# A change to a kernel

A Trainium2 kernel in raw Bass. Each change is traced through the code before it is run; then its result is given, and at the end why.

## The inputs

The reference program's inputs, by name, type and shape:

~~~text
L0_attn_x: float32 [16, 256, 128]
L0_attn_Wq: float32 [128, 128]
L0_attn_Wk: float32 [128, 128]
L0_attn_Wv: float32 [128, 128]
L0_attn_Wp: float32 [128, 128]
L0_attn_bp: float32 [128]
L0_attn_conv_w: float32 [128, 3]
L0_attn_conv_b: float32 [128]
L0_ffn_router_w: float32 [128, 8]
L0_ffn_router_b: float32 [8]
L0_ffn_gate_w: float32 [8, 128, 344]
L0_ffn_up_w: float32 [8, 128, 344]
L0_ffn_down_w: float32 [8, 344, 128]
L0_ffn_sh_gate_w: float32 [128, 344]
L0_ffn_sh_up_w: float32 [128, 344]
L0_ffn_sh_down_w: float32 [344, 128]
~~~

## The kernel

This version passes the check below. Parts that the changes do not touch are left out, as marked.

~~~python
from contextlib import ExitStack
import numpy as np
import concourse.bass as bass
from concourse import mybir
F32 = mybir.dt.float32
F32R = mybir.dt.float32r
I32 = mybir.dt.int32
ALU = mybir.AluOpType
ACT = mybir.ActivationFunctionType
AX = mybir.AxisListType
P = 128
BY_ACT = [0, 1, 4, 5]
NORM_VAR = [3, 11]
class Turn:
    def __init__(self, n, k, r, least):
        self.n, self.k, self.r, self.least = n, k, r, least
    def past(self, depth):
        if isinstance(self.n, int):
            return self.n >= depth
        assert self.least >= depth
        return True
def pipeline(eng, total, lag, ring, step, after={}, loop=True, peeled=1, first=0):
    def at(s, r, k, least):
        def turn(d):
            if isinstance(s, int):
                n = s - d
                return Turn(n, n % ring, n // ring, n) if 0 <= n < total else None
            return Turn(s - d, (k - d) % ring, r + (k - d) // ring, least - d)
        return turn
    def alone(steps):
        for s in steps:
            step(at(s, 0, s % ring, s))
            if s in after:
                after[s]()
    alone(range(first, peeled * ring if loop else total))
    if loop:
        with eng.Fori(peeled, total // ring) as r:
            for k in range(ring):
                step(at(r * ring + k, r, k, peeled * ring + k))
        if total - 1 in after:
            after[total - 1]()
    alone(range(total, total + lag))
def item(n, ring):
    return Turn(n, n % ring, n // ring, n)
def single(n, d, ring):
    return lambda at: item(n, ring) if at == d else None
def known(t, n):
    return isinstance(t.n, int) and t.n == n
# ... lines 49 to 57 left out
def build(nc, x, wqT, wkvT, wpT, bp, conv_w, conv_b, router_w, router_b,
          gate_w, up_w, down_w, sh_gate_w, sh_up_w, sh_down_w, out, slots, pair_out):
    B, S, D = x.shape
    NT = B * S // P
    G = 4
    NG = NT // G
    GT = G * P
# ... lines 65 to 68 left out
    E, _, F = gate_w.shape
    FC = [P, P, F - 2 * P]
    NC = len(FC)
    TILES = NT * 2 + E
# ... lines 73 to 79 left out
    with ExitStack() as ctx:
        def sb(name, shape, dt=F32):
            return ctx.enter_context(nc.sbuf_tensor(name, shape, dt))
        def sem(name):
            return ctx.enter_context(nc.semaphore(name))
        acc = sb("acc", [P, NT, D])
        rec = sb("rec", [P, NT, REC])
        xT = sb("xT", [P, NT * P])
# ... lines 88 to 91 left out
        work = sb("work", [P, 7368])
# ... lines 93 to 95 left out
        before = sb("before", [P, P])
# ... lines 97 to 110 left out
        tile_ends = sb("tile_ends", [P, 2, TILES])
        tile_expert = sb("tile_expert", [P, TILES], I32)
        slot_lo = sb("slot_lo", [P, NT], I32)
        slot_hi = sb("slot_hi", [P, NT], I32)
        tile_no = sb("tile_no", [P, TILES])
        mv = sb("mv", [P, NT, 2])
        small = sb("small", [P, 16, NT])
# ... lines 118 to 122 left out
        def area(base):
            at = [0]
            def take(*shape):
                n = int(np.prod(shape))
                v = base[:, at[0]:at[0] + n]
                at[0] += n
                if len(shape) == 2:
                    return v.rearrange("p (a b) -> p a b", a=shape[0])
                return v
            return take
        take = area(work)
# ... lines 134 to 141 stand in the diff
        kvm = take(2 * BG, D + HEADS)
        attn = take(G, D)
        atT = take(2, GT)
        take = area(work[:, routing_at:])
        L = take(NT, E)
        L2 = take(NT, E)
        tmp = take(NT, E)
        ex = take(NT, E)
        take = area(atT[:, :, :].rearrange("p a b -> p (a b)"))
        second = take(NT, E)
        upto = take(E, NT)
        chosen = take(NT, E)
        first = take(NT, E)
# ... lines 155 to 164 stand in the diff
        y_half = take(2, D)
        y_buf = take(4, D)
        xs = stage[:, :, :].rearrange("p a b -> p (a b)")[:, 0:8 * REC].rearrange("p (t w) -> p t w", w=REC)
        take = area(split)
        xh_s = take(2, GT)
        xl_s = take(2, GT)
        hh_s = take(2 * NC, GT)
        hl_s = take(2 * NC, GT)
        xh_e, xl_e = split_x[:, 0:2, :], split_x[:, 2:4, :]
        take = area(split)
        hh_e = take(2, FP)
        hl_e = take(2, FP)
        def w_gu(e, part, which):
            a = part * GU + which * F
            return W[:, e, a:a + F]
        def w_down(e):
            return W[:, e, 2 * GU:WCOLS].rearrange("p (c w) -> p c w", c=NC)
        PS = ctx.enter_context(nc.psum_tensor("PS", [P, 8, 512], F32))
        y_psum = PS[:, 6:8, :].rearrange("p b (t w) -> p (b t) w", w=2 * P)
        kv_psum = PS[:, 1:3, :].rearrange("p b (t w) -> p (b t) w", w=2 * D)
        consts_in = sem("consts_in")
        x_in = [sem(f"x_in{j}") for j in range(NG)]
# ... lines 187 to 194 left out
        w_split = sem("w_split")
# ... lines 196 to 200 left out
        xT_out = sem("xT_out")
# ... lines 202 to 204 left out
        shifted = sem("shifted")
        exp_ready = sem("exp_ready")
        chosen_ready = sem("chosen_ready")
        counts_mm = sem("counts_mm")
        counts_read = sem("counts_read")
# ... lines 210 to 221 left out
        state_mm = sem("state_mm")
        kvm_ready = sem("kvm_ready")
        num_mm = sem("num_mm")
        num_step = sem("num_step")
        attn_ready = sem("attn_ready")
        atT_mm = sem("atT_mm")
        loc_act = sem("loc_act")
# ... lines 229 to 232 left out
        proj_added = sem("proj_added")
        sh_xh = sem("sh_xh")
        sh_xl = sem("sh_xl")
        sh_gu_mm = sem("sh_gu_mm")
        sh_silu = sem("sh_silu")
        sh_h = sem("sh_h")
        sh_hh = sem("sh_hh")
        sh_hl = sem("sh_hl")
        sh_y_mm = sem("sh_y_mm")
        sh_y_act = sem("sh_y_act")
        sh_step = sem("sh_step")
        sh_added = sem("sh_added")
        h_clear = sem("h_clear")
# ... lines 246 to 275 left out
        def _(sp):
            for g in range(NG):
                sp.dma_start(acc[:, G * g:G * g + G, :], x_rows[:, G * g:G * g + G, :]).then_inc(x_in[g], 16)
# ... lines 279 to 283 left out
            def load_weights(gate, up, down, k):
                sp.dma_start(stage[:, k, 0:F], gate).then_inc(stage_in[k], 16)
                sp.dma_start(stage[:, k, F:GU], up).then_inc(stage_in[k], 16)
                d = stage[:, k, GU:].rearrange("p (c w) -> p c w", c=NC)
                sp.dma_start(d[:, 0:2, :], down[0:2 * P, :].rearrange("(c p) w -> p c w", p=P)).then_inc(stage_in[k], 16)
                sp.dma_start(d[0:FC[2], 2, :], down[2 * P:F, :]).then_inc(stage_in[k], 16)
# ... lines 290 to 300 left out
            for e in range(1, E):
                sp.wait_ge(w_split, e)
# ... lines 303 to 305 left out
            sp.wait_ge(w_split, E + 1)
            sp.wait_ge(spread, 16 * 2 * NT)
            def xs_load(turn):
# ... lines 309 to 314 left out
                sp.dma_start(xs[:, 4 * t.k:4 * t.k + 4, :],
                             slot_rows[:, bass.ds(t.n * 4, 4), :]).then_inc(xs_in[t.k], 16)
            pipeline(sp, TILES // 4, 0, 2, xs_load)
            for j in range(4):
                sp.wait_ge(y_sent[j], 16 * TILES // 4)
# ... lines 320 to 326 left out
            for j in range(4):
                sp.wait_ge(fin_ready, j + 1)
                sp.dma_start(out_rows[:, j * Q:(j + 1) * Q, :], acc[:, j * Q:(j + 1) * Q, :]).then_inc(stored, 16)
            sp.wait_ge(stored, 64)
        @block.gpsimd
        def _(pool):
# ... lines 333 to 363 left out
            for n in range(E + 1):
                if n == 4:
                    pool.wait_ge(consts_in, 16 * N_CONST)
                    pool.wait_ge(xn_ready, NG)
                    pool.tensor_tensor(acc[:, :, :], acc[:, :, :], bpb[:, :].unsqueeze(1).to_broadcast([P, NT, D]),
                                       ALU.add).then_inc(bias_added, 1)
# ... lines 370 to 372 left out
                if n in BY_ACT:
                    pool.wait_ge(w_high_act, BY_ACT.index(n) + 1)
# ... lines 375 to 380 left out
                pool.tensor_tensor(d[:, :, P:2 * P], d_in, d[:, :, 0:P].bitcast(F32), ALU.subtract).then_inc(w_split, 1)
# ... lines 382 to 427 left out
        def _(pe):
            pe.wait_ge(masks_ready, 1)
            pe.wait_ge(consts_in, 16 * N_CONST)
            def norm_step(turn):
                if t := turn(0):
                    pe.wait_ge(xn_ready, t.n + 1)
                    if t.past(2):
                        pe.wait_ge(xT_out, t.n - 1)
# ... lines 436 to 438 left out
                if t := turn(1):
                    pe.wait_ge(xT_out, t.n + 1)
                    for j in range(t.n * G, t.n * G + G):
                        m = nc.tensor.matmul(PS[:, 4, j * E:(j + 1) * E], xT[:, j * P:(j + 1) * P], router_sb[:, :],
                                             start=True, stop=True)
                    m.then_inc(logits_mm, 1)
            pipeline(pe, NG, 1, 2, norm_step, loop=False)
            def count_tokens():
                pe.wait_ge(chosen_ready, 1)
                m = chosen.rearrange("p t e -> p (t e)")
                nc.tensor.matmul(PS[:, 6, 0:NT * E], before[:, :], m, start=True, stop=True)
                nc.tensor.matmul(PS[:, 6, NT * E:2 * NT * E], ones[:, :], m, start=True, stop=True).then_inc(counts_mm, 1)
# ... lines 451 to 455 left out
            def shared_gate_up(t, chunks):
                pe.wait_ge(sh_xl, t.n + 1)
                for c in chunks:
                    if t.past(1):
                        pe.wait_ge(sh_h, (t.n - 1) * NC + c + 1)
                    for which in range(2):
                        a = which * F + c * P
                        m = products(PS[0:FC[c], NC * which + c, :],
# ... lines 464 to 473 stand in the diff
                    if t.past(1):
                        pe.wait_ge(q_ready, t.n)
                    nc.tensor.matmul(PS[:, 0, :], wq_sb[:, :], xr[:, t.k, :], start=True, stop=True).then_inc(q_mm, 1)
                if t := turn(1):
                    pe.wait_ge(k_ready, t.n + 1)
                    pe.wait_ge(v_act, t.n + 1)
                    if t.past(1):
                        pe.wait_ge(kvm_ready, t.n)
                    for j in range(G):
                        b, i = j // TB, j % TB
                        m = nc.tensor.matmul(PS[:, 3, b * (D + 1):(b + 1) * (D + 1)], kb[:, t.k * G + j, :],
                                             vb[:, t.k * G + j, :], start=(i == 0), stop=(i == TB - 1))
                    m.then_inc(state_mm, 1)
                if t := turn(0):
                    for j in range(G):
                        m = nc.tensor.matmul(PS[:, 1 + j // 2, (j % 2) * 2 * D:(j % 2 + 1) * 2 * D],
                                             xr[:, t.k, j * P:(j + 1) * P], wkv_sb[:, :], start=True, stop=True)
                    m.then_inc(kv_mm, 1)
                if t := turn(2):
# ... lines 493 to 503 stand in the diff
                    if t.past(1):
                        pe.wait_ge(attn_ready, t.n)
                    for j in range(G):
                        w = D + HEADS
                        m = nc.tensor.matmul(PS[:, 4 + j // 2, (j % 2) * w:(j % 2 + 1) * w],
                                             qT[:, t.k, j * P:(j + 1) * P], kvm[:, t.k * BG + j // TB, :],
                                             start=True, stop=True)
                    m.then_inc(num_mm, 1)
                if t := turn(2):
                    pe.wait_ge(at_ready, t.n + 1)
                    if t.past(1):
                        pe.wait_ge(proj_added, t.n)
                    for j in range(G):
# ... lines 517 to 525 stand in the diff
                if y := turn(2):
# ... lines 527 to 534 stand in the diff
                    m.then_inc(sh_y_mm, 1)
            def down(out_ap, wd, hidden):
                for c in range(NC):
                    nc.tensor.matmul(out_ap, hidden(c, 0), wd[0:FC[c], c, :], start=(c == 0), stop=False)
                    m = nc.tensor.matmul(out_ap[:, 0:D], hidden(c, 1), wd[0:FC[c], c, 0:P],
                                         start=False, stop=(c == NC - 1))
                return m
            def experts_of(first):
                return list(nc.values_load_multi_w_load_instructions(
                    tile_expert[0:1, bass.ds(first, 4)], engines=(mybir.EngineType.PE,), min_val=0, max_val=E - 1,
                    skip_runtime_bounds_check_because="a count of seven comparisons")[1])
            experts = {}
            def expert_step(turn):
                if t := turn(1):
                    if t.k == 7:
                        experts.update(enumerate(experts_of(t.n - 3), 4))
                    if t.k % 4 == 0:
                        experts.update(enumerate(experts_of(t.n), t.k))
                if t := turn(0):
                    pe.wait_ge(xs_in[t.k // 4], 16 * (t.r + 1))
                    if t.past(1):
                        pe.wait_ge(ex_xl, t.n)
                    nc.tensor.transpose(PS[:, 4, 0:P], xs[:, t.k, ROW],
                                        ident[:, :]).then_inc(ex_xT_mm, 1)
                if t := turn(1):
                    w = W[:, bass.ds(experts[t.k], 1), 0:2 * GU].rearrange("p e w -> p (e w)")
                    pe.wait_ge(ex_xl, t.n + 1)
                    if t.past(2):
                        pe.wait_ge(ex_h, t.n - 1)
                    p = t.k % 2
                    g, u = PS[:, p, 0:F], PS[:, 2 + p, 0:F]
                    nc.tensor.matmul(g, xh_e[:, p, :], w[:, 0:F], start=True, stop=False)
                    nc.tensor.matmul(g, xh_e[:, p, :], w[:, GU:GU + F], start=False, stop=False)
                    nc.tensor.matmul(u, xh_e[:, p, :], w[:, F:GU], start=True, stop=False)
                    nc.tensor.matmul(u, xh_e[:, p, :], w[:, GU + F:2 * GU], start=False, stop=False)
                    nc.tensor.matmul(g, xl_e[:, p, :], w[:, 0:F], start=False, stop=True)
                    nc.tensor.matmul(u, xl_e[:, p, :], w[:, F:GU], start=False, stop=True).then_inc(ex_gu_mm, 1)
                if t := turn(2):
                    pe.wait_ge(ex_h, t.n + 1)
# ... lines 574 to 580 stand in the diff
                    m.then_inc(ex_hT_mm, 1)
                if t := turn(3):
                    wd = W[:, bass.ds(experts[t.k], 1), 2 * GU:WCOLS].rearrange("p e (c w) -> p (e c) w", c=NC)
                    pe.wait_ge(ex_hl, t.n + 1)
                    if t.past(1):
                        pe.wait_ge(ex_y, t.n)
# ... lines 587 to 600 stand in the diff
            def high_parts(turns):
                for n in turns:
                    act.wait_ge(stage_in[n % 2], 64 * (n // 2 + 1))
                    e = (n - 1) % (E + 1)
                    nc.scalar.copy(W[:, e, 0:GU], stage[:, n % 2, 0:GU])
                    nc.scalar.copy(w_down(e)[:, :, 0:P],
                                   stage[:, n % 2, GU:].rearrange("p (c w) -> p c w", c=NC)).then_inc(w_high_act, 1)
            def root(h):
# ... lines 609 to 629 stand in the diff
                if t := turn(1):
                    act.wait_ge(q_mm, t.n + 1)
                    if t.past(2):
                        act.wait_ge(num_mm, t.n - 1)
                    nc.scalar.activation(qT[:, t.k, :], PS[:, 0, :], ACT.Relu, scale=-1.0).then_inc(act_step, 1)
                    act.wait_ge(act_step, 2 * t.n + 1)
                    nc.scalar.activation(qT[:, t.k, :], qT[:, t.k, :], ACT.Exp, scale=-1.0).then_inc(q_act, 1)
                    act.wait_ge(kv_mm, t.n + 1)
                    if t.past(2):
                        act.wait_ge(state_mm, t.n - 1)
                    kk = kb[:, t.k * G:(t.k + 1) * G, :]
                    nc.scalar.activation(kk, kv_psum[:, :, 0:D], ACT.Relu, scale=-1.0).then_inc(act_step, 1)
                    nc.scalar.copy(vb[:, t.k * G:(t.k + 1) * G, 0:D], kv_psum[:, :, D:2 * D]).then_inc(v_act, 1)
                    act.wait_ge(act_step, 2 * t.n + 2)
                    nc.scalar.activation(kk, kk, ACT.Exp, scale=-1.0).then_inc(k_act, 1)
                if t := turn(1):
# ... lines 646 to 660 stand in the diff
                    if t.past(1):
                        act.wait_ge(sh_added, t.n)
                    nc.scalar.copy(y_s, y_psum[:, :, P:2 * P]).then_inc(sh_y_act, 1)
                gu = turn(1)
                for c in range(NC + 1):
                    if gu and c < NC:
                        act.wait_ge(sh_gu_mm, gu.n * NC + c + 1)
                        if gu.past(1):
                            act.wait_ge(sh_h, (gu.n - 1) * NC + c + 1)
                        nc.scalar.activation(silu_s[0:FC[c], c, :], PS[0:FC[c], c, :], ACT.Silu).then_inc(sh_silu, 1)
                    if gu and c > 0:
                        act.wait_ge(sh_h, gu.n * NC + c)
                        if gu.past(2):
                            act.wait_ge(sh_y_mm, gu.n - 1)
                        f = FC[c - 1]
# ... lines 676 to 681 stand in the diff
                    if t.past(2):
                        act.wait_ge(ex_gu_mm, t.n - 1)
                    p = t.k % 2
                    nc.scalar.copy(xh_e[:, p, :], PS[:, 4, 0:P]).then_inc(ex_xh, 1)
                if t := turn(1):
                    p = t.k % 2
                    act.wait_ge(ex_gu_mm, t.n + 1)
                    if t.past(2):
                        act.wait_ge(ex_h, t.n - 1)
                    nc.scalar.activation(silu_e[:, p, :], PS[:, p, 0:F], ACT.Silu).then_inc(ex_silu, 1)
                if t := turn(2):
                    p = t.k % 2
                    act.wait_ge(ex_hT_mm, t.n + 1)
                    if t.past(2):
                        act.wait_ge(ex_y_mm, t.n - 1)
                    nc.scalar.copy(hh_e[:, p, :], PS[:, 6 + p, 0:FP]).then_inc(ex_hh, 1)
                if t := turn(3):
                    p = t.k % 2
                    act.wait_ge(ex_y_mm, t.n + 1)
                    act.wait_ge(meta_ready, 2 * t.r + t.k // 4 + 1)
                    if t.past(2):
# ... lines 703 to 715 stand in the diff
            c = Chain(dve, ln_step)
            for h in range(2):
                half = slice(h * NT // 2, (h + 1) * NT // 2)
                for t in range(NT)[half]:
                    if t % G == 0:
                        dve.wait_ge(x_in[t // G], 16)
                    m = V.bn_stats(stats[:, t, :], acc[:, t, :])
# ... lines 723 to 726 left out
                veps, std, r, t1, t2, rstd = (small[:, i, half] for i in range(6))
                c.link(V.tensor_scalar(veps, mv[:, half, 1], EPS, None, ALU.add))
# ... lines 729 to 731 left out
                c.link(V.tensor_tensor(t1, r, r, ALU.mult))
                c.link(V.tensor_tensor(t2, t1, veps, ALU.mult))
                c.link(V.tensor_scalar(t1, t2, -0.5, 1.5, ALU.mult, ALU.add))
                c.link(V.tensor_tensor(rstd, r, t1, ALU.mult))
                for t in range(NT)[half]:
                    m = V.tensor_scalar(rec[:, t, ROW], acc[:, t, :], mv[:, t, 0:1], small[:, 5, t:t + 1],
# ... lines 738 to 743 stand in the diff
            def by_expert(v):
                return v.unsqueeze(1).to_broadcast([P, NT, E])
            (m1, i1, m2, i2, ssum, e2, p1, p2, t1, t2, w1, w2, hi, lo, first_low, second_low) = (
                small[:, i, :] for i in range(16))
            dve.wait_ge(masks_ready, 1)
            dve.wait_ge(consts_in, 16 * N_CONST)
            dve.wait_ge(logits_mm, NG)
            c.link(V.tensor_tensor(L, PS[:, 4, 0:NT * E].rearrange("p (t e) -> p t e", e=E), by_expert(rbias[:, :]), ALU.add))
            c.link(V.tensor_reduce(m1, L, AX.X, ALU.max))
            V.tensor_tensor(ex, L, by_token(m1), ALU.subtract).then_inc(shifted, 1)
            def largest(values, m, i, mask):
                c.link(V.tensor_tensor(tmp, values, by_token(m), ALU.is_equal))
                c.link(V.scalar_tensor_tensor(tmp, tmp, -float(E), by_expert(expert_id_up[:, :]), ALU.mult, ALU.add))
                c.link(V.tensor_reduce(i, tmp, AX.X, ALU.min))
                c.link(V.tensor_tensor(mask, by_expert(expert_id[:, :]), by_token(i), ALU.is_equal))
            largest(L, m1, i1, first)
            c.link(V.scalar_tensor_tensor(L2, first, -3.0e38, L, ALU.mult, ALU.add))
            c.link(V.tensor_reduce(m2, L2, AX.X, ALU.max))
            V.tensor_tensor(e2, m2, m1, ALU.subtract).then_inc(shifted, 1)
            largest(L2, m2, i2, second)
            V.tensor_tensor(chosen, first, second, ALU.add).then_inc(chosen_ready, 1)
            n_tiles, ends, base = cols[:, 0, :], cols[:, 1, :], cols[:, 2, :]
            def experts_tiles():
                dve.wait_ge(exp_ready, 1)
                V.tensor_reduce(ssum, ex, AX.X, ALU.add)
                dve.wait_ge(counts_mm, 1)
                V.tensor_copy(totals, PS[:, 6, NT * E:2 * NT * E].rearrange("p (t e) -> p e t", e=E))
                V.tensor_copy(pos, PS[:, 6, 0:NT * E].rearrange("p (t e) -> p t e", e=E)).then_inc(counts_read, 1)
                dve.wait_ge(counts_read, 1)
# ... lines 773 to 780 left out
            def pairs_slots():
# ... lines 782 to 785 left out
                c.link(V.tensor_tensor(pos, pos, upto.rearrange("p e t -> p t e"), ALU.add))
                c.link(V.tensor_tensor(pos, pos, chosen, ALU.mult))
                dve.wait_ge(bias_added, 1)
            def lower_and_higher():
                V.tensor_reduce(hi, pos, AX.X, ALU.max)
                c.link(V.tensor_reduce(lo, pos, AX.X, ALU.add))
                c.link(V.tensor_tensor(lo, lo, hi, ALU.subtract))
                V.tensor_scalar(slot_hi[:, :], hi, float(REC // 2), 1.0, ALU.mult, ALU.add)
                V.tensor_scalar(slot_lo[:, :], lo, float(REC // 2), None, ALU.mult)
                dve.wait_ge(exp_ready, 2)
                c.link(V.reciprocal(p1, ssum))
                c.link(V.tensor_tensor(p2, e2, p1, ALU.mult))
            def weights():
                c.link(V.scalar_tensor_tensor(t1, p1, 1e-20, p2, ALU.add, ALU.add))
                c.link(V.reciprocal(t2, t1))
                V.tensor_tensor(w1, p1, t2, ALU.mult)
                V.tensor_tensor(w2, p2, t2, ALU.mult)
                V.tensor_tensor(first_low, i1, i2, ALU.is_lt)
                c.link(V.tensor_tensor(second_low, i1, i2, ALU.is_gt))
                V.tensor_tensor(m1, w1, first_low, ALU.mult)
                V.tensor_tensor(m2, w2, second_low, ALU.mult)
                V.tensor_tensor(p1, w1, second_low, ALU.mult)
                c.link(V.tensor_tensor(p2, w2, first_low, ALU.mult))
                V.tensor_tensor(rec[:, :, 1], m1, m2, ALU.add)
# ... lines 810 to 841 stand in the diff
                    if t.past(2):
                        dve.wait_ge(num_mm, t.n - 1)
                    st = PS[:, 3, 0:BG * (D + 1)].rearrange("p (b w) -> p b w", b=BG)
                    km = kvm[:, t.k * BG:(t.k + 1) * BG, :]
                    V.tensor_tensor(km[:, :, 0:D], st[:, :, 0:D], head_block[:, :, :].rearrange("p h d -> p (h d)")
                                    .unsqueeze(1).to_broadcast([P, BG, D]), ALU.mult)
                    V.tensor_tensor(km[:, :, D:D + HEADS], st[:, :, D:D + 1].to_broadcast([P, BG, HEADS]),
                                    head_rows[:, :].unsqueeze(1).to_broadcast([P, BG, HEADS]), ALU.mult).then_inc(kvm_ready, 1)
                if t := turn(0):
                    dve.wait_ge(q_act, t.n + 1)
                    V.scalar_tensor_tensor(qT[:, t.k, :], PS[:, 0, :], 0.0, qT[:, t.k, :],
                                           ALU.max, ALU.add).then_inc(q_ready, 1)
                if t := turn(2):
                    dve.wait_ge(atT_mm, t.n + 1)
                    dve.wait_ge(loc_ready, t.n + 1)
# ... lines 857 to 865 stand in the diff
                    V.scalar_tensor_tensor(kk, kv_psum[:, :, 0:D], 0.0, kk, ALU.max, ALU.add).then_inc(k_ready, 1)
                if t := turn(1):
                    dve.wait_ge(num_mm, t.n + 1)
                    for b in range(2):
                        m = V.tensor_scalar(den[:, 2 * b:2 * b + 2, :], num_psum[b][:, :, D:D + HEADS], 1e-6, None, ALU.max)
                    m.then_inc(num_step, 1)
                    l3 = loc[:, t.k, :].rearrange(seq, s=S)
                    x3 = xT[:, bass.ds(t.n * GT, GT)].rearrange(seq, s=S)
                    dve.wait_ge(loc_act, t.n + 1)
                    V.scalar_tensor_tensor(l3[:, :, 1:S], x3[:, :, 0:S - 1], cw[:, 0:1], l3[:, :, 1:S],
                                           ALU.mult, ALU.add).then_inc(conv_step, 1)
# ... lines 877 to 879 left out
                    V.scalar_tensor_tensor(l3[:, :, 0:S - 1], x3[:, :, 1:S], cw[:, 2:3], l3[:, :, 0:S - 1],
                                           ALU.mult, ALU.add).then_inc(loc_ready, 1)
                    dve.wait_ge(num_step, 2 * t.n + 2)
                    if t.past(1):
                        dve.wait_ge(atT_mm, t.n)
                    for b in range(2):
                        m = V.tensor_tensor(attn[:, 2 * b:2 * b + 2, :].rearrange("p t (h d) -> p t h d", d=HD),
                                            num_psum[b][:, :, 0:D].rearrange("p t (h d) -> p t h d", d=HD),
                                            rden[:, 2 * b:2 * b + 2, :].unsqueeze(3).to_broadcast([P, 2, HEADS, HD]),
# ... lines 889 to 902 stand in the diff
                    p = t.k % 2
                    V.tensor_tensor(xl_e[:, p, :], PS[:, 4, 0:P], xh_e[:, p, :].bitcast(F32),
                                    ALU.subtract).then_inc(ex_xl, 1)
                if t := turn(1):
                    p = t.k % 2
                    dve.wait_ge(ex_silu, t.n + 1)
                    if t.past(2):
                        dve.wait_ge(ex_hT_mm, t.n - 1)
                    V.tensor_tensor(h_e[:, p, 0:F], PS[:, 2 + p, 0:F], silu_e[:, p, :], ALU.mult).then_inc(ex_h, 1)
                if t := turn(2):
                    p = t.k % 2
                    dve.wait_ge(ex_hh, t.n + 1)
                    V.tensor_tensor(hl_e[:, p, :], PS[:, 6 + p, 0:FP], hh_e[:, p, :].bitcast(F32),
                                    ALU.subtract).then_inc(ex_hl, 1)
                if t := turn(3):
                    p = t.k % 2
                    dve.wait_ge(ex_y_act, t.n + 1)
                    if t.past(4):
# ... lines 921 to 930 stand in the diff
                a = acc[:, j * Q:(j + 1) * Q, :]
                V.tensor_tensor(a, a, xT[:, j * Q * P:(j + 1) * Q * P].rearrange("p (t d) -> p t d", d=D),
                                ALU.add).then_inc(fin_step, 1)
                dve.wait_ge(fin_step, j + 1)
                V.tensor_tensor(a, a, rec[:, j * Q:(j + 1) * Q, ROW], ALU.add).then_inc(fin_ready, 1)
# ... lines 936 to 960 left out
~~~

## The check

Each version is built for the chip and then run in the instruction-level simulator with its race detector on. The run must end, and the outputs must be finite and agree with the reference within bounds. A version can fail by a data race, a semaphore race, a deadlock, NaN or inf, wrong values, a read of memory that it has not written, or a refusal by the build. The simulator fills memory that was never written with NaN and refuses most reads of bytes that still belong to an earlier tile.

## Change 1, to the kernel above

~~~diff
--- before.py
+++ after.py
@@ -134,8 +134,8 @@
         xr = take(2, GT)
         qT = take(2, GT)
         kb = take(2 * G, D)
+        loc = take(2, GT)
         vb = take(2 * G, D + 1)
-        loc = take(2, GT)
         routing_at = 4 * 2 * GT + 2 * G * (D + 1)
         den = take(G, HEADS)
         rden = take(G, HEADS)
@@ -155,10 +155,11 @@
         pos = first
         totals = second.rearrange("p t e -> p (t e)").rearrange("p (e t) -> p e t", e=E)
         stats = work[:, routing_at:routing_at + NT * 6].rearrange("p (t s) -> p t s", s=6)
-        take = area(work)
+        take = area(work[:, GT:])
         silu_s = take(NC, GT)
         h_s = take(NC, GT)
         y_s = take(G, D)
+        take = area(work)
         FP = NC * P
         silu_e = take(2, F)
         h_e = take(2, FP)
@@ -464,10 +465,6 @@
                                      (W[:, E, a:a + FC[c]], W[:, E, GU + a:GU + a + FC[c]]),
                                      (xh_s[:, t.k, :], xl_s[:, t.k, :]))
                     m.then_inc(sh_gu_mm, 1)
-            def shared_begins():
-                pe.wait_ge(w_split, 1)
-                pe.wait_ge(kvm_ready, NG)
-                shared_gate_up(item(0, 2), (0,))
             def attention_step(turn):
                 if t := turn(0):
                     pe.wait_ge(xr_in[t.k], 16 * (t.r + 1))
@@ -493,11 +490,13 @@
                     pe.wait_ge(attn_ready, t.n + 1)
                     if t.past(1):
                         pe.wait_ge(at_ready, t.n)
+                    else:
+                        pe.wait_ge(sh_added, NG)
                     for j in range(G):
                         m = nc.tensor.transpose(PS[:, 6, j * P:(j + 1) * P], attn[:, j, :], ident[:, :])
                     m.then_inc(atT_mm, 1)
                     if known(t, NG - 1):
-                        shared_gate_up(item(0, 2), range(1, NC))
+                        expert_step(lambda d: item(1 - d, 8) if d < 2 else None)
                 if t := turn(1):
                     pe.wait_ge(kvm_ready, t.n + 1)
                     pe.wait_ge(q_ready, t.n + 1)
@@ -517,9 +516,6 @@
                         m = nc.tensor.matmul(PS[:, 7, j * D:(j + 1) * D], atT[:, t.k, j * P:(j + 1) * P], wp_sb[:, :],
                                              start=True, stop=True)
                     m.then_inc(proj_mm, 1)
-            pipeline(pe, NG, 2, 2, attention_step, peeled=2,
-                     after={0: count_tokens, 1: lambda: pe.wait_ge(counts_read, 1),
-                            NG: shared_begins})
             def shared_step(turn):
                 if t := turn(1):
                     shared_gate_up(t, range(NC))
@@ -527,8 +523,6 @@
                     pe.wait_ge(sh_hl, y.n * NC + NC)
                     if y.past(1):
                         pe.wait_ge(sh_added, y.n)
-                    else:
-                        pe.wait_ge(proj_added, NG)
                     for j in range(G):
                         m = down(PS[:, 6 + j // 2, (j % 2) * 2 * P:(j % 2 + 1) * 2 * P], w_down(E),
                                  lambda c, h, j=j: (hh_s, hl_s)[h][0:FC[c], y.k * NC + c, j * P:(j + 1) * P])
@@ -574,7 +568,7 @@
                     if t.past(2):
                         pe.wait_ge(ex_hl, t.n - 1)
                     else:
-                        pe.wait_ge(sh_added, NG)
+                        pe.wait_ge(proj_added, NG)
                     p = t.k % 2
                     for c in range(NC):
                         m = nc.tensor.transpose(PS[:, 6 + p, c * P:(c + 1) * P], h_e[:, p, c * P:(c + 1) * P], ident[:, :])
@@ -587,14 +581,22 @@
                     p = t.k % 2
                     down(PS[:, 5, 0:2 * P], wd,
                          lambda c, h, p=p: (hh_e, hl_e)[h][0:FC[c], p, c * P:(c + 1) * P]).then_inc(ex_y_mm, 1)
+            def after_first_products():
+                count_tokens()
+                pe.wait_ge(counts_read, 1)
+            def attention_begins():
+                pe.wait_ge(sh_h, NG * NC)
+                attention_step(single(0, 0, 2))
             def experts_begin():
-                pe.wait_ge(sh_h, NG * NC)
                 pe.wait_ge(tiles_ready, 1)
                 pe.wait_ge(w_split, E + 1)
                 pe.wait_ge(h_clear, 1)
+                pe.wait_ge(attn_ready, NG)
                 expert_step(single(0, 0, 8))
-                expert_step(lambda d: item(1 - d, 8) if d < 2 else None)
-            pipeline(pe, NG, 2, 2, shared_step, peeled=2, first=2, after={NG: experts_begin})
+            pe.wait_ge(w_split, 1)
+            pe.wait_ge(shifted, 1)
+            pipeline(pe, NG, 2, 2, shared_step, peeled=2, after={1: after_first_products, NG: attention_begins})
+            pipeline(pe, NG, 2, 2, attention_step, peeled=2, first=1, after={NG: experts_begin})
             pipeline(pe, TILES, 3, 8, expert_step, first=2)
         @block.scalar
         def _(act):
@@ -609,21 +611,24 @@
                 half = slice(h * NT // 2, (h + 1) * NT // 2)
                 act.wait_ge(ln_step, NORM_VAR[h])
                 nc.scalar.activation(small[:, 1, half], small[:, 0, half], ACT.Sqrt).then_inc(std_ready, 1)
+            def shared_high(t):
+                if t.past(2):
+                    act.wait_ge(sh_gu_mm, NC * (t.n - 1))
+                nc.scalar.copy(xh_s[:, t.k, :], xT[:, bass.ds(t.n * GT, GT)]).then_inc(sh_xh, 1)
             def norm_step(turn):
                 t = turn(0)
                 act.wait_ge(xT_mm, t.n + 1)
                 nc.scalar.copy(xT[:, t.n * GT:(t.n + 1) * GT], PS[:, t.k, :]).then_inc(xT_out, 1)
             root(0)
             pipeline(act, NG, 0, 2, norm_step, loop=False,
-                     after={0: lambda: high_parts(BY_ACT[:1]), 1: lambda: high_parts(BY_ACT[1:2]), 2: lambda: root(1)})
-            def first_exponentials():
-                act.wait_ge(shifted, 1)
-                nc.scalar.activation(ex, ex, ACT.Exp).then_inc(exp_ready, 1)
-                high_parts(BY_ACT[2:3])
-            def second_exponentials():
-                act.wait_ge(shifted, 2)
-                nc.scalar.activation(small[:, 5, :], small[:, 5, :], ACT.Exp).then_inc(exp_ready, 1)
-                high_parts(BY_ACT[3:])
+                     after={0: lambda: high_parts(BY_ACT[:1]), 1: lambda: high_parts(BY_ACT[1:2]), 2: lambda: root(1),
+                            5: lambda: shared_high(item(0, 2)), 6: lambda: shared_high(item(1, 2))})
+            act.wait_ge(shifted, 1)
+            nc.scalar.activation(ex, ex, ACT.Exp).then_inc(exp_ready, 1)
+            high_parts(BY_ACT[2:3])
+            act.wait_ge(shifted, 2)
+            nc.scalar.activation(small[:, 5, :], small[:, 5, :], ACT.Exp).then_inc(exp_ready, 1)
+            high_parts(BY_ACT[3:])
             def attention_step(turn):
                 if t := turn(0):
                     act.dma_start(xr[:, t.k, :], xT[:, bass.ds(t.n * GT, GT)]).then_inc(xr_in[t.k], 16)
@@ -646,15 +651,10 @@
                     if t.past(2):
                         act.wait_ge(at_ready, t.n - 1)
                         act.sem_inc(act_holds, 1)
+                    elif t.n == 1:
+                        act.wait_ge(sh_added, NG)
                     nc.scalar.activation(loc[:, t.k, :], xT[:, bass.ds(t.n * GT, GT)], ACT.Identity,
                                          bias=cb[:, 0:1], scale=cw[:, 1:2]).then_inc(loc_act, 1)
-            act.wait_ge(xT_out, NG)
-            pipeline(act, NG, 1, 2, attention_step, peeled=2,
-                     after={0: first_exponentials, 1: second_exponentials})
-            def shared_high(t):
-                if t.past(2):
-                    act.wait_ge(sh_gu_mm, NC * (t.n - 1))
-                nc.scalar.copy(xh_s[:, t.k, :], xT[:, bass.ds(t.n * GT, GT)]).then_inc(sh_xh, 1)
             def shared_step(turn):
                 if t := turn(3):
                     act.wait_ge(sh_y_mm, t.n + 1)
@@ -676,6 +676,12 @@
                         nc.scalar.copy(hh_s[0:f, gu.k * NC + c - 1, :], h_s[0:f, c - 1, :]).then_inc(sh_hh, 1)
                     if c == 0 and (t := turn(0)) and t.past(2):
                         shared_high(t)
+            def attention_load():
+                act.wait_ge(xT_out, NG)
+                attention_step(single(0, 0, 2))
+            def attention_begins():
+                act.wait_ge(sh_hl, NG * NC)
+                attention_step(lambda d: item(1 - d, 2) if d < 2 else None)
             def expert_step(turn):
                 if t := turn(0):
                     act.wait_ge(ex_xT_mm, t.n + 1)
@@ -703,13 +709,11 @@
                         act.wait_ge(ex_y, t.n - 1)
                     nc.scalar.activation(y_half[:, p, :], PS[:, 5, P:2 * P], ACT.Copy,
                                          scale=wslot[:, t.k:t.k + 1]).then_inc(ex_y_act, 1)
-            for n in range(2):
-                shared_high(item(n, 2))
+            pipeline(act, NG, 3, 2, shared_step, peeled=2, first=1,
+                     after={NG: attention_load, NG + 1: attention_begins})
+            pipeline(act, NG, 1, 2, attention_step, peeled=2, first=2)
             act.wait_ge(num_mm, NG)
-            pipeline(act, NG, 3, 2, shared_step, peeled=2, first=1,
-                     after={NG: lambda: expert_step(single(0, 0, 8)),
-                            NG + 1: lambda: expert_step(lambda d: item(1 - d, 8) if d < 2 else None)})
-            pipeline(act, TILES, 3, 8, expert_step, first=2)
+            pipeline(act, TILES, 3, 8, expert_step)
         @block.vector
         def _(dve):
             V = nc.vector
@@ -738,6 +742,34 @@
                                         ALU.subtract, ALU.mult)
                     if t % G == G - 1:
                         m.then_inc(xn_ready, 1)
+            def shared_low(t):
+                dve.wait_ge(sh_xh, t.n + 1)
+                V.tensor_tensor(xl_s[:, t.k, :], xT[:, bass.ds(t.n * GT, GT)], xh_s[:, t.k, :].bitcast(F32),
+                                ALU.subtract).then_inc(sh_xl, 1)
+            def shared_step(turn):
+                if t := turn(3):
+                    dve.wait_ge(sh_y_act, t.n + 1)
+                    a = acc[:, bass.ds(t.n * G, G), :]
+                    V.tensor_tensor(a, y_psum[:, :, 0:P], a, ALU.add).then_inc(sh_step, 1)
+                    dve.wait_ge(sh_step, t.n + 1)
+                    V.tensor_tensor(a, a, y_s, ALU.add).then_inc(sh_added, 1)
+                gu = turn(1)
+                for c in range(NC + 1):
+                    if gu and c < NC:
+                        f, m = FC[c], gu.n * NC + c
+                        dve.wait_ge(sh_silu, m + 1)
+                        if gu.past(1):
+                            dve.wait_ge(sh_hl, m - NC + 1)
+                        V.tensor_tensor(h_s[0:f, c, :], PS[0:f, NC + c, :], silu_s[0:f, c, :], ALU.mult).then_inc(sh_h, 1)
+                    if gu and c > 0:
+                        f, c1 = FC[c - 1], c - 1
+                        dve.wait_ge(sh_hh, gu.n * NC + c)
+                        V.tensor_tensor(hl_s[0:f, gu.k * NC + c1, :], h_s[0:f, c1, :],
+                                        hh_s[0:f, gu.k * NC + c1, :].bitcast(F32), ALU.subtract).then_inc(sh_hl, 1)
+                    if c == 0 and (t := turn(0)) and t.past(2):
+                        shared_low(t)
+            for n in range(2):
+                shared_low(item(n, 2))
             c = Chain(dve, rt_step)
             def by_token(v):
                 return v.unsqueeze(2).to_broadcast([P, NT, E])
@@ -810,32 +842,6 @@
                 V.tensor_tensor(rec[:, :, REC - 1], p1, p2, ALU.add).then_inc(routed, 1)
             num_psum = [PS[:, 4 + b, 0:2 * (D + HEADS)].rearrange("p (t w) -> p t w", t=2) for b in range(2)]
             seq = "p (b s) -> p b s"
-            def shared_low(t):
-                dve.wait_ge(sh_xh, t.n + 1)
-                V.tensor_tensor(xl_s[:, t.k, :], xT[:, bass.ds(t.n * GT, GT)], xh_s[:, t.k, :].bitcast(F32),
-                                ALU.subtract).then_inc(sh_xl, 1)
-            def shared_step(turn):
-                if t := turn(3):
-                    dve.wait_ge(sh_y_act, t.n + 1)
-                    a = acc[:, bass.ds(t.n * G, G), :]
-                    V.tensor_tensor(a, y_psum[:, :, 0:P], a, ALU.add).then_inc(sh_step, 1)
-                    dve.wait_ge(sh_step, t.n + 1)
-                    V.tensor_tensor(a, a, y_s, ALU.add).then_inc(sh_added, 1)
-                gu = turn(1)
-                for c in range(NC + 1):
-                    if gu and c < NC:
-                        f, m = FC[c], gu.n * NC + c
-                        dve.wait_ge(sh_silu, m + 1)
-                        if gu.past(1):
-                            dve.wait_ge(sh_hl, m - NC + 1)
-                        V.tensor_tensor(h_s[0:f, c, :], PS[0:f, NC + c, :], silu_s[0:f, c, :], ALU.mult).then_inc(sh_h, 1)
-                    if gu and c > 0:
-                        f, c1 = FC[c - 1], c - 1
-                        dve.wait_ge(sh_hh, gu.n * NC + c)
-                        V.tensor_tensor(hl_s[0:f, gu.k * NC + c1, :], h_s[0:f, c1, :],
-                                        hh_s[0:f, gu.k * NC + c1, :].bitcast(F32), ALU.subtract).then_inc(sh_hl, 1)
-                    if c == 0 and (t := turn(0)) and t.past(2):
-                        shared_low(t)
             def attention_step(turn):
                 if t := turn(1):
                     dve.wait_ge(state_mm, t.n + 1)
@@ -857,9 +863,6 @@
                     if t.past(2):
                         dve.wait_ge(proj_mm, t.n - 1)
                     V.tensor_tensor(atT[:, t.k, :], PS[:, 6, :], loc[:, t.k, :], ALU.add).then_inc(at_ready, 1)
-                    for n in range(2):
-                        if known(t, NG - 2 + n):
-                            shared_low(item(n, 2))
                 if t := turn(0):
                     dve.wait_ge(k_act, t.n + 1)
                     kk = kb[:, t.k * G:(t.k + 1) * G, :]
@@ -889,14 +892,9 @@
                                             ALU.mult)
                     m.then_inc(attn_ready, 1)
                 if t := turn(2):
-                    if known(t, NG - 1):
-                        shared_step(single(0, 1, 2))
                     dve.wait_ge(proj_mm, t.n + 1)
                     a = acc[:, bass.ds(t.n * G, G), :].rearrange("p t d -> p (t d)")
                     V.tensor_tensor(a, PS[:, 7, :], a, ALU.add).then_inc(proj_added, 1)
-            pipeline(dve, NG, 2, 2, attention_step, peeled=2,
-                     after={0: experts_tiles, 1: pairs_slots, 2: lower_and_higher, 3: weights})
-            V.memset(h_e[:, :, F:FP], 0.0).then_inc(h_clear, 1)
             def expert_step(turn):
                 if t := turn(0):
                     dve.wait_ge(ex_xh, t.n + 1)
@@ -921,10 +919,20 @@
                         dve.wait_ge(y_sent[t.k % 4], 16 * (2 * t.r + t.k // 4))
                     V.scalar_tensor_tensor(y_buf[:, t.k % 4, :], PS[:, 5, 0:P],
                                            wslot[:, t.k:t.k + 1], y_half[:, p, :], ALU.mult, ALU.add).then_inc(ex_y, 1)
-            pipeline(dve, NG, 3, 2, shared_step, peeled=2, first=2,
-                     after={NG: lambda: expert_step(single(0, 0, 8)),
-                            NG + 1: lambda: expert_step(lambda d: item(1 - d, 8) if d < 2 else None)})
-            pipeline(dve, TILES, 3, 8, expert_step, first=2)
+            def low_and_weights():
+                lower_and_higher()
+                weights()
+            def experts_begin():
+                dve.wait_ge(state_mm, NG)
+                dve.wait_ge(num_mm, NG)
+                V.memset(h_e[:, :, F:FP], 0.0).then_inc(h_clear, 1)
+                expert_step(single(0, 0, 8))
+            pipeline(dve, NG, 3, 2, shared_step, peeled=2, first=1,
+                     after={1: experts_tiles, 2: pairs_slots, 3: low_and_weights,
+                            NG + 1: lambda: attention_step(single(0, 0, 2))})
+            pipeline(dve, NG, 2, 2, attention_step, peeled=2, first=1,
+                     after={NG: experts_begin})
+            pipeline(dve, TILES, 3, 8, expert_step, first=1)
             Q = NT // 4
             for j in range(4):
                 dve.wait_ge(pair_in[j], 32)
~~~

### Trace

1. Hunks in order.
- Work layout: `loc = take(2, GT)` moves ahead of `vb`; `routing_at` is unchanged.
- `silu_s, h_s, y_s` now start at `work[:, GT:]`; `silu_e, h_e` restart at `work`.
- PE: `shared_begins` goes; the attention transposes on bank 6 gain `pe.wait_ge(sh_added, NG)` for t.n below 1; the last turn(2) calls `expert_step` for items 1 and 0; shared y loses its `proj_added` wait; the first expert transposes into bank 6+p wait `proj_added` NG; shared runs before attention.
- ACT: `shared_high` moves into the norm pipeline's `after`; both exponentials run straight after; `loc` at t.n == 1 waits `sh_added`; shared, attention and experts are reordered.
- DVE: `shared_low`/`shared_step` move up; the pipelines are reordered, with routing steps placed in the shared pipeline.

2. Sizes. GT = 4·128 = 512. `sh_h` and its kin count NC = 3 per group. PSUM gate/up chunks use banks 0..5 (`NC * which + c`), shared y banks 6,7. NORM_VAR and the `root(1)` position at after 2 suggest NG = 8: `after={... 5:..., 6:...}` requires NG at least 7, and `NT//2` halves. With NG = 8, NT = 32; `before` products use `PS[:, 6, 0:2*NT*E]`, and 2·32·8 = 512 fits one bank, with E = 8 ("a count of seven comparisons"). `PS[:, 4, 0:NT*E]` holds logits, 256 columns.

3. Work layout in floats per partition. xr 0..1024, qT 1024..2048, kb (8·128) 2048..3072, loc 3072..4096, vb (8·129 = 1032) 4096..5128. routing_at = 4·1024 + 1032 = 5128, so it still ends the same prefix. These offsets assume `take = area(work)` puts xr first, as the printed context shows. From 5128: den, rden (4·HEADS each), kvm, attn (512), atT (1024). 7368 − 5128 = 2240; with BG = GT/S, TB = S/P. If HEADS = 4 and BG = 2: 16+16+4·132 = 528+512+1024 = 2096; with HEADS = 8: 32+32+544+512+1024 = 2144. BG = 4 with HEADS = 8 gives 2688, too large. The exact values are left out, but the layout past 5128 does not change.

4. Shared scratch: silu_s 512..2048, h_s 2048..3584, y_s 3584..4096. So shared scratch covers qT, kb, loc, and leaves xr (0..512 slot 0 and 512..1024 slot 1) half covered: xr slot 0 is 0..512, free; xr slot 1 overlaps silu_s chunk 0. vb at 4096 and the routing area at 5128 stay outside shared scratch. That explains the move of loc: the routing buffers (L, L2, tmp, ex) live during shared work, and they are at 5128 and up. Does the column of ones in `vb[..., D]` survive? It lies in 4096..5128, untouched by y_s, which ends at 4096.

5. Does bn `stats` (routing_at.., NT·6 = 192) meet anything? It is DVE-only in the norm phase, before routing; the order is the unchanged one.

6. Routing against attention buffers. L, L2, tmp, ex: 4·256 = 1024 from 5128 cover 5128..6152, that is den, rden, kvm, attn. second, upto, chosen, first sit on atT. Who writes kvm first? DVE attention turn(1), after `low_and_weights` on DVE. Reads of `chosen` by PE in `count_tokens` precede attention on PE, and DVE waits `counts_mm`. ACT's `ex` Exp is waited by `exp_ready` in `experts_tiles`. Same-engine DVE hazards: `V.tensor_reduce(ssum, ex...)` was before, and DVE's own `counts_read` wait lies between; ordering closes.

7. PE shared start: `pe.wait_ge(w_split, 1)`, `pe.wait_ge(shifted, 1)`. Gate/up products write banks 0..5. Who last read these? Norm transposes went to `PS[:, t.k, :]` (banks 0,1), copied by ACT with `xT_out`; PE's norm turn(1) waited `xT_out` t.n+1 up to 8. Bank 4 logits are read by DVE in `L`, and `shifted` 1 comes two linked instructions later. Both close. Pool's w_split 1 comes from n = 0, whose expert index is (0−1)%(E+1) = E, the shared weights. Good.

8. PE shared pipeline: NG = 8, lag 2, ring 2, peeled 2, no `first`. Steps s = 0,1, loop r = 1..3, then 8, 9. Step s: turn(1) is gate/up for s−1, turn(2) is y for s−2. At s = 1 gate/up of item 0, then `after[1]`: `count_tokens` (waits `chosen_ready`, writes bank 6), then waits `counts_read` 1. Loop s = 2: gate/up 1, y 0 on banks 6,7. Bank 6 was read by DVE before `counts_read`. So the lost `proj_added` wait is replaced by order. In the loop y.past(1) for turn(2): `least` at k = 0 is 2−2 = 0; `past(1)` asserts least >= depth when n is a register. Is n a register for s = 2? The loop starts at peeled = 2 turns of the ring? `first, peeled * ring` is 4.

9. Correction: peeled = 2 with ring 2 peels steps 0..3; the loop runs r = 2..3, steps 4..7. least for turn(2) at k = 0 is 4−2 = 2, so past(1) and past(2) hold. For turn(3) on ACT/DVE, least 1: past(1) would hold; ACT turn(3) has `t.past(1)`? The printed `if t.past(1): act.wait_ge(sh_added, t.n)` is in it: 1 >= 1 holds. `after` keys: 1, 2, 3 lie in the peeled steps; key NG = 8 is in the tail, NG+1 = 9 too. All reached. `elif t.n == 1` in ACT with t.n a register: reached only where `t.past(2)` is false, hence an int. In the loop turn(1) least is 3, past(2) true. Closed. On PE attention the `else` at past(1): turn(2) least 2, true in loop.

10. Deadlock over `chosen_ready`. PE at s = 1 waits for DVE routing. DVE sequence: norms, `shared_low` 0,1 (waits `sh_xh` from ACT after norm copies 5, 6), routing, then `chosen`, then shared pipeline from first = 1. DVE `shared_low(1)` needs `sh_xh` 2: ACT after step 6 of norm, which needs `xT_mm` 7 and `high_parts`, `root(1)`. root(1) waits `ln_step` 11, from DVE half 2, before `shared_low`. `xn_ready` 8 comes earlier on DVE. No cycle. high_parts(BY_ACT[1:2]) is n = 1, waiting stage_in[1]; fine.

11. ACT: after norms, waits `shifted` 1 then exp, `high_parts` n = 4: `stage_in[0]` 64·3. The SP load of n = 4 requires `w_split` of 3 (`sp.wait_ge(w_split, e)`). Pool splits n = 3 by itself; n = 4 waits `xn_ready`. Then `shifted` 2, Exp of `small[:, 5]`, then high_parts 5, which needs w_split ≥ 4, reached with n = 3's Pool split. Pool n = 4 also does `acc += bias`, reading and writing acc after `xn_ready`. No dependence on PE shared work. SP's `for e in range(1, E)` waits only w_split and left-out lines. No cycle printed.

12. Bias and `acc`: shared_step turn(3) on DVE adds into acc; DVE waits `bias_added` in `pairs_slots`, now `after` 2; DVE turn(3) first occurs at s = 3. Step 3's body runs after after[2]. Closed: `dve.wait_ge(bias_added, 1)` precedes. Pool's bias waits only consts_in and xn_ready.

13. DVE shared pipeline first = 1, s = 1: turn(1) item 0: waits `sh_silu`. ACT s = 1: waits `sh_gu_mm`. PE s = 1 does those first, before `count_tokens`. DVE then `experts_tiles`: `exp_ready` 1, `counts_mm` 1, given by PE after[1]; PE waits `counts_read`. Fine. ACT goes on: c loop waits sh_gu_mm, sh_h. The step-0 turn for PE, s = 0: turn(1) is None, turn(2) None; nothing. `if c == 0 and (t := turn(0)) and t.past(2)`: at s = 1, t.n = 1, past(2) false. s = 2: shared_high(2) waits `sh_gu_mm` 3·1 = 3. `shared_low(2)` writes xl_s slot 0; gate/up 0 done by sh_gu via silu chain? DVE waits `sh_xh` 3, whose ACT wait covers gate/up 0 wholly. Good.

14. xh_s write timing: `shared_high` in norm writes `split`-area bytes at xh_s; split is separate from work as printed, and `take = area(split)` also underlies hh_e. What else uses split early is left out; `shared_high(0)` formerly ran after `attention`. `split_x[:, 0:2, :]` is separate naming for xh_e, apparently its own buffer. The bytes of hh_e/hl_e overlay xh_s and following: 2·384·2 = 1536 floats cover xh_s, xl_s partly; expert items write hh_e in turn(2) only, after all shared work on ACT.

15. silu_s first write at ACT s = 1: bytes 512..2048 are xr slot 1, qT. Prior users: none in work there except bn stats at 5128. h_s, y_s likewise. The `ex` bytes outside. Good.

16. Attention start. ACT after step 8: `attention_load`: waits `xT_out` 8, `attention_step` with turn(0) item 0: DMA into xr slot 0 (0..512). Shared scratch begins at 512, so no overlap with live silu_s. At this point shared item 7 gate/up is done by ACT step 8. After step 9: `act.wait_ge(sh_hl, 24)`, then attention s = 1: turn(0) item 1 DMA into xr slot 1 (512..1024), overlying silu_s chunk 0. silu_s last reads were by DVE h_s multiplies; DVE's last `sh_hl` follows them on the in-order queue, h_s read waiting `sh_hh` which waits `sh_h`. Closed. turn(1) item 0: qT slot 0 at 1024..1536 (silu_s), kb slot 0 2048..2560 (h_s): sh_hl 24 covers h_s reads by DVE, and ACT's own reads by hh_s done (sh_hh waited by DVE). vb outside. loc slot 0 3072..3584 lies in h_s chunk 2: covered. loc slot 1 3584..4096 is y_s: item 1 waits `sh_added` 8, at `elif t.n == 1`. y_s is read by DVE `a + y_s` with `sh_added`. Closed.

17. kb slot 1: 2560..3072, h_s: covered by sh_hl too.

18. ACT order at step 9 and 10: pipeline act tail: alone(8..10). Step 10: turn(3) item 7: y copy waits `sh_y_mm` 8, after attention_begins at 9. attention s = 1 turn(1) item 0 waits `q_mm` 1 and `kv_mm` 1 from PE. PE: step 8: gate/up item 7, y item 6; after[8] `attention_begins`: waits `sh_h` 24, then attention_step item 0 turn(0): waits xr_in, gives q_mm, kv_mm. Then PE step 9: y item 7. sh_h 24 comes from DVE step 8. y item 6 waits `sh_added` 6 (y.n = 6), from DVE turn(3) item 5 at step 8, ordered first there; ACT turn(3) item 5 at its step 8 first. Good. y item 7 on PE step 9 waits sh_hl 24 and `sh_added` 7: DVE turn(3) item 6, step 9; ACT turn(3) item 6 at step 9, before its after[9]. ACT after[8] DMA load does not block. Good: ACT after[9] waits kv_mm 1 already given; `kv` writes banks 1,2 and q bank 0.

19. DVE: step 9: turn(3) item 6; after[NG+1 = 9]: attention_step single 0: turn(0): waits `q_act` 1, `k_act` 1 from ACT after[9]. Then step 10: turn(3) item 7 waits `sh_y_act` 8 by ACT step 10. ACT at after[9] item 0 turn(1): `loc` no wait at t.n = 0. ACT step 10: copy y waits `sh_added` 7, DVE step 9. No cycle. DVE turn(0) first: qT slot write, kb.

20. Banks at attention start: PE q to bank 0, kv to banks 1,2 with `sh_h` 24: bank 0..2 gates were read by ACT silu (sh_silu, waited by DVE before sh_h), banks 3..5 up read by DVE before sh_h. State bank 3, num banks 4,5 follow. Bank 6 atT: waits sh_added 8. Bank 7 proj: turn(2) later, waits at_ready, same queue. DVE's and ACT's y_psum reads finish before sh_added (ACT: sh_y_act waited by DVE). Closed.

21. PE attention pipeline first = 1: s = 1: turn(1) item 0 state, turn(0) item 1. turn(0) item 1: `xr_in[1]` 16 given by ACT after[9]. PE `q_ready`, `k_ready`, `v_act` from DVE. DVE pipeline first = 1 after step 10. ACT attention first = 2: at s = 2 turn(1) item 1: `q_mm` 2, `kv_mm` 2; loc waits sh_added 8, given by DVE step 10, which needs only ACT step 10, earlier on ACT. Good. ACT step 2 DMA of xr slot 0 item 2: its guard lines are left out.

22. Attention against Pool/others: `attn` and `kvm` writes over ex, L: DVE only, after weights. `attn` 5128+ region read by PE; Pool reading? `small` is separate. `slots` reads by Pool of rec/slot_lo: `routed` in weights, separate buffers. The `weights()` order after `lower_and_higher` directly: last instruction `c.link(p2)`; t1 next reads p1,p2: linked. Within `lower_and_higher`, `V.tensor_reduce(hi…)` then a `c.link` lo, subtract waits. `pairs_slots` ends with linked `pos`. But `V.tensor_reduce(ssum, ex)` was earlier with counts_read wait after; p1 = reciprocal(ssum) later. Closed.

23. `first = pos` etc. on atT bytes: at_ready write by DVE, all routing reads earlier, on DVE but for PE's reads of `chosen`; DVE's own are covered by its linked waits, PE's by the wait on `counts_mm`.

24. Experts start. PE attention step 8 `after` NG: `experts_begin`: waits tiles_ready, w_split 9, h_clear 1, `attn_ready` 8, then transpose item 0 into bank 4. Order: PE step 8: turn(2) item 6, turn(1) item 7 num (banks 4,5). `attn_ready` 8 from DVE step 8 turn(1), after which banks 4,5 are read (num_psum den also DVE, earlier). `h_clear` from DVE after[NG] `experts_begin`: waits `state_mm` 8, `num_mm` 8, memsets h_e[:, :, F:]. h_clear comes after DVE step 8, no dependence on PE after[8]. DVE then `expert_step(single 0)`: waits ex_xh 1, from ACT. ACT expert pipeline starts from s = 0 after `num_mm` 8: turn(0) waits `ex_xT_mm` 1. The first xs_load waits `w_split` 9 and spread, which need only earlier PE work. But does `xs` overlay stage, fully consumed by w_split. OK. DVE stalls at ex_xh until PE transposes: PE waits h_clear, given. Good.

25. h_e bytes: silu_e 2·F then h_e 2·384. F is between 257 and 384; work 0..1536 at most: xr, qT slot 0 at 1024..1536. xr last PE reads by kv_mm/q_mm (item 7, before state_mm 8 on the in-order PE queue). qT reads by num_mm. DVE memset waits both. ACT silu_e after `num_mm` 8. h_e product writes after. y_half, y_buf follow: 1536..2304 or less, reaching qT slot 1 (1536..2048) and kb slot 0 (2048..2560): kb read by state_mm, done; written on DVE earlier. loc from 3072 is clear of them. Good: loc item 7 is still read in DVE turn(2) at s = 9, after experts item 0; and atT, attn lie beyond 5128. wslot etc. are separate.

26. PE step 9 (s = 9): turn(2) item 7: waits attn_ready 8, at_ready 7, transposes to bank 6, atT_mm; `known(t, NG-1)`: expert_step with d=0 item 1, d=1 item 0: `experts_of(0)` loads since k = 0; item 1 transpose waits `ex_xl` 1 (t.n = 1) : from DVE after[8] expert_step 0. Writes bank 4. Item 0 gate/up: g bank 0, u bank 2 with p = 0. Bank 0 q read by DVE `q_ready` 8; PE waited q_ready 8 for num item 7. Banks 1,2 kv: k_ready, v_act 8 waited. Bank 3 state: kvm_ready 8. All closed. ACT then `ex_silu`; ACT also copied q bank 0: q_act before.

27. Then PE turn(2) waits `at_ready` 8 from DVE s = 9: DVE waits atT_mm 8, loc_ready 8; DVE attention s = 9 turn(2) follows after[8]. No need of ex work from PE after item 0 xl. DVE turn(2): at_ready 8, then proj_mm 8, proj_added. Good. ACT expert s = 1: turn(0) item 1 waits ex_xT_mm 2, silu item 0; s = 2 blocks on ex_xT_mm 3. DVE experts first = 1: item 1 xl after attention ends: ex_xl 2. PE expert first = 2: item 2 waits ex_xl 2 (t.n). Fine.

28. Bank 6 for the first ex transposes: p = 0 bank 6, p = 1 bank 7: wait `proj_added` 8, covers bank 7 and bank 6 (at_ready earlier on DVE). Bank 5 y of experts: turn(3) later; attn_ready 8 passed. hh_e overlay of xh_s: PE's shared reads ended with sh_added. hl_e by DVE: likewise, later.

29. Do expert x halves collide? `split_x` has its own name; ex_xh writes after ACT num_mm 8. Shared and attention are all past on ACT. DVE ex_xl wait ex_xh. `xT` read by final sum: DMA pair loads into xT and rec are gated by the `y_sent` waits. xT is now read last by attention (loc_ready 8, ACT loc). SP's pair-load guard is the `y_sent` waits; those follow expert y, which follow proj_added on DVE and ACT loc. Closed.

30. `act_holds` increments: ACT `sem_inc(act_holds, 1)` at past(2), unchanged count. It is unaffected. The l3 in-place by DVE waits loc_act.

31. Race-detector view of ACT's `loc` slot 0 item 0 against PE reads of hh_s: separate. Against SP/queue DMA: `act.dma_start(xr...)` reads xT, written by ACT, guarded by `act.wait_ge(xT_out, NG)`. `shared_high` item 0 reads xT written by ACT itself at group 0, at `after` 5: is a wait on xT_out present before? Formerly `act.wait_ge(xT_out, NG)` stood before `shared_high`; it now stands only in `attention_load`. Same-engine read-after-write with no semaphore: the Trainium skill states deep pipelines and that same-engine read-after-write without a wait was read stale on DVE for adjacent ops, one intervening op removing it; ScalarE likewise has a stale case. Here item 0's xT is 5 groups old; ACT's waits on `xT_mm` 6 cover: PE waits `xT_out` t.n−1 for transposes, so xT_mm 6 (t.n = 5) implies xT_out 4, so group 0 is ordered by semaphore. Item 1 at after 6: xT_out ≥ 5, group 1 ordered. So keys 5 and 6 are late enough. Later shared_high(2..7) in the pipeline: ACT by then waited `sh_gu_mm`, and PE passed norm with `xT_out` 8. Closed. DVE `shared_low` reads xT group n after `sh_xh`, transitively ordered.

32. `small[:, 5, :]` Exp and `ex` on ACT wait `shifted`; PE's `shifted` wait of 1 meets the same increments: `shifted` 1 can only be from the first. No semaphore race. `sh_added` NG waits are monotone.

33. Weights: shared y uses w_down(E), ready by w_split 1 high and low. Pool's low part d and `GU` inside. ACT's high part for n = 0 by w_high_act. Fine.

34. Weighing. Nothing printed fails. The riskiest new access is the `loc` slot 1 write over `y_s`, closed by `act.wait_ge(sh_added, NG)`; next the xr slot 1 DMA over `silu_s`, closed by `act.wait_ge(sh_hl, NG * NC)`. Residual doubt lies in left-out lines such as Pool's and the vb ones. The forecast is a pass.

Verdict before the run: it passes the check (chance of passing: 77 in 100).

### Result

The version passed the check.

## Why change 1 passed

A near version failed with a data race:

~~~text
RaceCondition: Single-core race (core 0)
WRITE(work) without proper synchronization with prior op READ(work) which is DVE instruction #230, but this WRITE is only synchronized with DVE instructions through #228.
Prior Instruction I-3527 : DVE TensorTensor wait:S[sh_step]>=8 out=[dt.float32@acc_set+3584:[[4096, 128], [1, 512]]] in=[dt.float32@acc_set+3584:[[4096, 128], [1, 512]], dt.float32@work_set+3584:[[7368, 128], [1, 512]]] op=AluOpType.add  update:S[sh_added]++1
[cut]
~~~

From that version to this one:

~~~diff
--- before.py
+++ after.py
@@ -652,4 +652,6 @@
                         act.wait_ge(at_ready, t.n - 1)
                         act.sem_inc(act_holds, 1)
+                    elif t.n == 1:
+                        act.wait_ge(sh_added, NG)
                     nc.scalar.activation(loc[:, t.k, :], xT[:, bass.ds(t.n * GT, GT)], ACT.Identity,
                                          bias=cb[:, 0:1], scale=cw[:, 1:2]).then_inc(loc_act, 1)
~~~

The change lays attention buffers over shared-expert scratch. `silu_s` starts at 512, so `y_s` occupies 512 + 1536 + 1536 = 3584 to 4096. With `loc` now at 3072, its second slot is the same 3584 to 4096.

ACT writes that slot for item 1 while DVE may still run the last shared add, `V.tensor_tensor(a, a, y_s, ALU.add).then_inc(sh_added, 1)`. The wait `act.wait_ge(sh_hl, NG * NC)` covers only `silu_s` and `h_s`. The lines that keep it right are `elif t.n == 1: act.wait_ge(sh_added, NG)`.

The near version lacks just those two lines. Its message names the prior read: a DVE TensorTensor waiting `S[sh_step]>=8`, reading `work_set+3584` with 512 columns and incrementing `sh_added`. That is item 7's add of `y_s`. The writer is cut; in the printed code the first later write of those bytes is ACT's `loc` activation for item 1, where the two lines add the wait. Being synchronised only through #228 fits a chain that ends at an earlier DVE step, likely `k_ready` of attention item 0, which PE waits for before `kv_mm` 2.

The deciding rule is in the code and the message: overlapping bytes on two engines, at least one access a write, need an order between them, here a semaphore. Slot 0 of `loc` lies over `h_s`, which `sh_hl` covers. Later turns wait `at_ready`.

On a chip. No chip run of this version is shown, and a pass in the simulator leaves that open.

The trace in hindsight. The forecast was right. Step 16 decided it: `loc` slot 1 is 3584 to 4096, exactly `y_s`, closed by the wait on `sh_added`; step 34 ranked it as the riskiest access, and the near version's message names those bytes.

At least four statements are false. Step 8 says "Steps s = 0,1, loop r = 1..3" and a least of "2−2 = 0"; `peeled * ring` is 4, so steps 0 to 3 are peeled, r is 2 and 3, and the least is 2. Step 9 corrects this. Step 4 gives a wrong reason for the move of `loc`: the routing buffers start at 5128 either way, while the move takes `vb` out of the shared scratch, which ends at 4096. Step 21 says that `v_act` comes from DVE, but ACT's copy into `vb` increments it. Step 21 also says that the guard of the item 2 DMA into `xr` slot 0 is left out; no line is left out there, and the guard is the previous step's ACT waits on `q_mm` and `kv_mm`.

Step 2 inferred NG = 8; `S[sh_step]>=8` supports it. Step 3's head counts are guesses. Step 22 rests on `Chain`, and steps 14 and 29 partly rest on left-out lines. The pass settles these doubts for the simulator only.

To carry over. When phases are reordered and one phase's buffers overlay another's scratch, list each overlapping slot and find the wait that covers the last reader of exactly those bytes; here `sh_hl` covered `h_s` but not `y_s`, which needed `sh_added`.
